# A change to a kernel

A Trainium2 kernel in raw Bass. Each change is traced through the code before it is run; then its result is given, and at the end why.

## The inputs

From the reference program:

~~~python
kernel_name = 'mk_xattn_ffn_d2_seqx_r4_0f9454'
~~~

The reference program's inputs, by name, type and shape:

~~~text
x: float32 [1, 2048, 256]
ctx_1024: float32 [1, 1601, 256]
L0_xattn_Wq: float32 [256, 128]
L0_xattn_Wk: float32 [256, 128]
L0_xattn_Wv: float32 [256, 128]
L0_xattn_Wo: float32 [128, 256]
L0_xattn_bo: float32 [256]
L0_xattn_Wfc: float32 [256, 256]
L0_xattn_ln_gamma: float32 [256]
L0_xattn_ln_beta: float32 [256]
L0_ffn_router_w: float32 [8, 256]
L0_ffn_expert_bias: float32 [8]
L0_ffn_w1: float32 [8, 512, 256]
L0_ffn_w3: float32 [8, 512, 256]
L0_ffn_w2: float32 [8, 256, 512]
L0_ffn_sw1: float32 [2, 512, 256]
L0_ffn_sw3: float32 [2, 512, 256]
L0_ffn_sw2: float32 [2, 256, 512]
L1_xattn_Wq_c: float32 [256, 256]
L1_xattn_bq_c: float32 [256]
L1_xattn_Wk_s: float32 [256, 256]
L1_xattn_bk_s: float32 [256]
L1_xattn_Wv_s: float32 [256, 256]
L1_xattn_bv_s: float32 [256]
L1_xattn_Wq_s: float32 [256, 256]
L1_xattn_bq_s: float32 [256]
L1_xattn_Wk_c: float32 [256, 256]
L1_xattn_bk_c: float32 [256]
L1_xattn_Wv_c: float32 [256, 256]
L1_xattn_bv_c: float32 [256]
L1_xattn_Wg: float32 [256, 512]
L1_xattn_bg: float32 [256]
L1_ffn_gate_W: float32 [8, 256]
L1_ffn_expert_W: float32 [8, 256, 256]
L1_ffn_out_W: float32 [256, 256]
~~~

## The kernel

This version passes the check below. Parts that the changes do not touch are left out, as marked.

~~~python
import concourse.bass as bass
from concourse import mybir
from contextlib import ExitStack
F32 = mybir.dt.float32
F32R = mybir.dt.float32r
I32 = mybir.dt.int32
ALU = mybir.AluOpType
ACT = mybir.ActivationFunctionType
AX = mybir.AxisListType.X
ds = bass.ds
P = 128
D = 256
DC = D // P
S = 2048
NT = S // P
C = 1601
NC = -(-C // P)
CP = NC * P
HA = 128
E = 8
NSH = 2
F = 512
EPS = 1e-5
BIG = 3.0e38
RT = 256
NR = (2 * S + E * (RT - 1)) // RT
def pairs(eng, n, body):
    main = (n - 2) // 2 * 2
    if main > 0:
        with eng.Fori(0, main // 2) as j:
            body(j * 2, 0, True)
            body(j * 2 + 1, 1, True)
    for i in range(main, n):
        body(i, i % 2, i + 2 < n)
def fours(eng, n, body):
    with eng.Fori(0, n // 4 - 1) as j:
        for q in range(4):
            body(j * 4 + q, q, True)
    for q in range(4):
        body(n - 4 + q, q, False)
def pairs3(eng, n, body):
    main = (n - 3) // 2 * 2
    with eng.Fori(0, main // 2) as j:
        body(j * 2, 0, 4)
        body(j * 2 + 1, 1, 4)
    for i in range(main, n):
        body(i, i % 2, n - i)
def turns(eng, n, body):
    for i in range(2, n):
        body(i, i % 2, i < n - 1)
def mm3(pe, out, wh, wl, xh, xl, first, last):
    pe.matmul(out, wh, xh, start=first, stop=False)
    pe.matmul(out, wh, xl, start=False, stop=False)
    return pe.matmul(out, wl, xh, start=False, stop=last)
def build(nc, A, out):
    top = ExitStack()
    with top:
        def sb(ctx, name, shape, dt=F32):
            return ctx.enter_context(nc.sbuf_tensor(name, shape, dt))
        def split_pair(ctx, name, shape):
            return sb(ctx, name + "_hi", shape, F32R), sb(ctx, name + "_lo", shape, F32R)
        banks = [top.enter_context(nc.psum_tensor(f"bank{i}", [P, 512], F32)) for i in range(0, 4)]
        wide = top.enter_context(nc.psum_tensor("wide", [P, 4 * 512], F32))
        X = sb(top, "X", [P, NT * D])
        ident = sb(top, "ident", [P, P])
        MV = sb(top, "MV", [P, 2 * NT])
        RSTD = sb(top, "RSTD", [P, NT])
        SHIFT = sb(top, "SHIFT", [P, NT])
        mhalf = sb(top, "mhalf", [P, NT])
        stats = sb(top, "stats", [P, 6 * NT])
        rows = sb(top, "rows", [P, 9 * D])
        GAMMA, BETA, BFC, BV_S, BV_C, BG = (rows[:, j * D:(j + 1) * D] for j in range(6))
        BIASE = rows[:, 6 * D:6 * D + E]
        cols = sb(top, "cols", [P, 16])
        BO, BQC, BKS, BQS, BKC = (cols[:, 2 * j:2 * j + 2] for j in range(5))
        CT_hi, CT_lo = split_pair(top, "CT", [P, DC, CP])
        free_sems = [nc.alloc_semaphore(f"signal{i}") for i in range(140)]
        scattered, gathered, stored_results = (nc.alloc_semaphore(n) for n in ("scattered", "gathered", "stored_results"))
        def sems(ctx, names):
            got = [free_sems.pop(0) for _ in names.split()]
            def give_back():
                for s in got:
                    nc.gpsimd.sem_clear(s)
                free_sems.extend(got)
            ctx.callback(give_back)
            return got
        waiting_loads = []
        def start_loads(sp):
            for dst, dram, sem in waiting_loads:
                sp.dma_start(dst, dram.rearrange("(c p) n -> p c n", p=P)).then_inc(sem, 16)
            waiting_loads.clear()
        def blk_loads(blk, then=None):
            if waiting_loads or then:
                @blk.sync
                def _(sp):
                    start_loads(sp)
                    if then:
                        then(sp)
        def row_statistics(dve, src, st):
            def partial(g):
                for i in range(4 * g, 4 * g + 4):
                    dve.bn_stats(out=stats[:, 6 * i:6 * i + 6], in_=src[:, D * i:D * i + D]).then_inc(st, 1)
            partial(0)
            for g in range(NT // 4):
                if g + 1 < NT // 4:
                    partial(g + 1)
                dve.wait_ge(st, 8 * g + 4)
                for i in range(4 * g, 4 * g + 4):
                    dve.bn_aggr(out=MV[:, 2 * i:2 * i + 2], in_=stats[:, 6 * i:6 * i + 6]).then_inc(st, 1)
        def inverse_deviations(pool, st, ve, rs):
            for g in range(NT // 4):
                four = RSTD[:, 4 * g:4 * g + 4]
                pool.wait_ge(st, min(8 * g + 12, 2 * NT))
                pool.tensor_scalar(four, MV[:, 8 * g + 1:8 * g + 8:2], EPS, None, ALU.add).then_inc(ve, 1)
                pool.wait_ge(ve, g + 1)
                pool.tensor_tensor(four, four, mhalf[:, 0:4], ALU.pow).then_inc(rs, 1)
        def shifts(dve):
            return dve.scalar_tensor_tensor(out=SHIFT[:, :], in0=MV[:, 0::2], scalar=-1.0, in1=RSTD[:, :], op0=ALU.mult,
                                            op1=ALU.mult)
        def request(ctx, tag, spec, until_split=None):
            total = sum(kc * n for kc, n in spec.values())
            if until_split is None:
                raw = sb(ctx, tag + "raw", [P, total])
            hi, lo = split_pair(ctx, tag, [P, total])
            if until_split is not None:
                raw = sb(until_split, tag + "raw", [P, total])
            loaded = sems(ctx, " ".join(f"{tag}ld{j}" for j in range(len(spec))))
            at, off = {}, 0
            for (name, (kc, n)), sem in zip(spec.items(), loaded):
                r, h, l = (t[:, off:off + kc * n].rearrange("p (c n) -> p c n", c=kc) for t in (raw, hi, lo))
                waiting_loads.append((r, A[name], sem))
                at[name] = (h, l, r, sem)
                off += kc * n
            return at
        def split_now(tag, *groups):
            with ExitStack() as ctx:
                hi_done, lo_done = sems(ctx, f"{tag}hi {tag}lo")
                blk = ctx.enter_context(nc.Block())
                items = [m for g in groups for m in g.values()]
                blk_loads(blk)
                @blk.scalar
                def _(act):
                    for j, (hi, lo, raw, loaded) in enumerate(items):
                        act.wait_ge(loaded, 16)
                        act.activation(hi, raw, ACT.Copy).then_inc(hi_done, 1)
                @blk.vector
                def _(dve):
                    for j, (hi, lo, raw, loaded) in enumerate(items):
                        dve.wait_ge(hi_done, j + 1)
                        dve.tensor_tensor(lo, raw, hi.bitcast(F32), ALU.subtract).then_inc(lo_done, 1)
        def transpose_pass(tag, n, kc, source, products, evac, on_pool=None):
            with ExitStack() as ctx:
                t_in = sb(ctx, tag + "tin", [P, 2, kc, P])
                s_hi, s_lo = split_pair(ctx, tag + "slot", [P, 2, kc, P])
                fi, td, hd, ld, md, de = sems(ctx, " ".join(tag + s for s in "fi td hd ld md de".split()))
                blk = ctx.enter_context(nc.Block())
                blk_loads(blk)
                if on_pool:
                    blk.gpsimd(on_pool)
                @blk.vector
                def _(dve):
# ... lines 162 to 208 left out
        def request_shared(ctx, tag, e, raw):
            loaded = sems(ctx, f"{tag}ld1 {tag}ld3 {tag}ld2")
# ... lines 211 to 214 left out
        def shared_expert(tag, raw, loads, XT_hi, XT_lo, on_pool=None, after=None):
            NB, FC, TB = S // 512, F // P, 4
            W = DC * F * 2 + FC * D
            with ExitStack() as ctx:
# ... lines 219 to 222 left out
                (whi, wlo, hd, sd, gd, ghi, glo, yd, yf) = sems(
# ... lines 224 to 326 left out
        def routed_experts(table, rows_in, rows_out):
# ... lines 328 to 331 left out
            with ExitStack() as ctx:
# ... lines 333 to 340 left out
                (l0, l1, l2, xl0, xl1, td, xhi, xlo, whi, w0, w1, w2, hd, sd, gd, ghi, glo, yd, ye, ysf) = sems(
# ... lines 342 to 376 left out
                def _(pool):
                    pool.sem_inc(ysf, 2)
                    def store(j, par, half, first):
                        pool.wait_ge(ye, j + 1 + 1)
                        pool.wait_ge(yd, 1)
                        pool.dma_start(rows_out[ds(j * RT, RT), :].rearrange("(t p) d -> p t d", p=P),
                                       ys[:, par, :].rearrange("p (t d) -> p t d", d=D)).then_inc(stored_results, 16)
                        pool.wait_ge(stored_results, 16 * (j + 1))
# ... lines 385 to 517 left out
        def ingest(tag, XT_hi, XT_lo, keep=None, statistics=True):
            with ExitStack() as ctx:
                xn = keep if keep is not None else sb(ctx, tag + "xn", [P, 4 * D])
                t_in = sb(ctx, tag + "tin", [P, 4 * D]) if keep is not None else xn
                st, ve, rs, ns, xe, xo, td, hd, ld, kd = sems(
# ... lines 523 to 585 left out
        def static_pass(tag, n, src_hi, src_lo, products, act_evac, dve_evac, by_pairs=None, on_sync=None):
            with ExitStack() as ctx:
                md, ae, de, pmd, pae, pde = sems(ctx, " ".join(tag + x for x in "md ae de pmd pae pde".split()))
# ... lines 589 to 623 left out
        def attention(tag, nq, Q_hi, Q_lo, Wq_hi, Wq_lo, bq, kc, scale, nk, nk_cols, K_hi, K_lo, V_hi, V_lo, vw,
# ... lines 625 to 628 left out
            with ExitStack() as ctx:
# ... lines 630 to 638 left out
                (s_done, t_done, pv_done, q_done, thi, tlo, qhi, qlo, mx, exp_done, o_free, f_act, chain, inv_done) = sems(
# ... lines 640 to 840 left out
        def first_attention(Q_hi, Q_lo, scale, K_hi, K_lo, V_hi, V_lo, wof, router, Fx, XT_hi, XT_lo, LG, on_sync):
# ... lines 842 to 846 left out
            with ExitStack() as ctx:
# ... lines 848 to 858 left out
                (s_done, t_done, pv_done, thi, tlo, mx, exp_done, f_act, chain, inv_done) = sems(
                    ctx, " ".join("a0" + s for s in "s t pv thi tlo mx ex fa ch iv".split()))
                (with_beta, summed, cx_high, cx_split, joined, added, stat1, inv1, normal1, scaled, residual, stat2, inv2,
                 normal2, turned, high_done, low_done, logits_done, kept) = sems(
# ... lines 863 to 1109 left out
        def row_logits(tag, W, XT_hi, XT_lo, LG, bias):
            wh, wl, raw, loaded = W
            NB = S // 512
            with ExitStack() as ctx:
                by_expert = sb(ctx, tag + "by_expert", [E, S])
                wd, lgd, cpd, tpd = sems(ctx, " ".join(tag + s for s in "wd lgd cpd tpd".split()))
# ... lines 1116 to 1147 left out
        def moe_phase(ph, w12, pos, table, XT_hi, XT_lo, XN, LG, raw, loaded):
            rows_out = nc.dram_tensor("routed_results", (NR * RT, D), F32, kind="Internal").ap()
            with ExitStack() as ctx:
# ... lines 1151 to 1163 left out
                ones = sb(ctx, "ones", [P, P])
                ones_r = sb(ctx, "ones_r", [P, P], F32R)
                below = sb(ctx, "below", [P, P], F32R)
                rk, ch, xp, pm = sems(ctx, "rk rch rxp rpm")
                blk = ctx.enter_context(nc.Block())
                def wide3(t, n=NT):
                    return t.unsqueeze(2).to_broadcast([P, n, E])
                @blk.gpsimd
                def _(pool):
                    pool.iota(ranki[:, :, :], pattern=[[0, NT], [-1, E]], base=E, channel_multiplier=0).then_inc(rk, 1)
                    pool.iota(limi[:, :, :], pattern=[[0, E], [RT, E]], base=0, channel_multiplier=0).then_inc(rk, 1)
                    pool.iota(tli[:, :, :], pattern=[[1, NR + 1], [0, E]], base=0, channel_multiplier=0).then_inc(rk, 1)
                    pool.memset(ones[:, :], 1.0).then_inc(rk, 1)
                    pool.wait_ge(rk, 4)
                    pool.affine_select(out=below[:, :], in_=ones[:, :], compare_op=ALU.is_gt, fill=0.0, base=0,
                                       pattern=[[1, P]], channel_multiplier=-1).then_inc(rk, 1)
                @blk.scalar
                def _(act):
                    act.wait_ge(rk, 4)
                    act.activation(ones_r[:, :], ones[:, :], ACT.Copy).then_inc(pm, 1)
                    act.wait_ge(xp, 1)
                    act.activation(ex[:, :], dd[:, :], ACT.Exp).then_inc(xp, 1)
                @blk.tensor
                def _(pe):
                    pe.wait_ge(rk, 5)
                    pe.wait_ge(pm, 2)
                    m = chosen[:, :, :].rearrange("p i e -> p (i e)")
                    pe.matmul(banks[0][:, 0:NT * E], below[:, :], m, start=True, stop=True)
                    pe.matmul(banks[1][:, 0:NT * E], ones_r[:, :], m, start=True, stop=True).then_inc(pm, 1)
                @blk.vector
                def _(dve):
                    count = [0]
                    def link(ins):
                        count[0] += 1
                        ins.then_inc(ch, 1)
                        dve.wait_ge(ch, count[0])
                    def first_of_largest(logits, m, oh):
                        link(dve.reduce_max(m[:, :], logits, AX))
                        link(dve.tensor_tensor(t3[:, :, :], logits, wide3(m[:, :]), ALU.is_equal))
                        link(dve.tensor_tensor(t3[:, :, :], t3[:, :, :], rank[:, :, :], ALU.mult))
                        link(dve.reduce_max(tm[:, :], t3[:, :, :], AX))
                        link(dve.tensor_tensor(oh[:, :, :], rank[:, :, :], wide3(tm[:, :]), ALU.is_equal))
                    dve.wait_ge(rk, 5)
                    link(dve.tensor_copy(rank[:, :, :], ranki[:, :, :]))
                    link(dve.tensor_copy(lim[:, :, :], limi[:, :, :]))
                    link(dve.tensor_copy(tl[:, :, :], tli[:, :, :]))
                    first_of_largest(LG[:, :, :], m1, oh1)
                    link(dve.scalar_tensor_tensor(out=LG2[:, :, :], in0=oh1[:, :, :], scalar=-BIG, in1=LG[:, :, :],
                                                  op0=ALU.mult, op1=ALU.add))
                    first_of_largest(LG2[:, :, :], m2, oh2)
                    dve.tensor_tensor(dd[:, :], m2[:, :], m1[:, :], ALU.subtract).then_inc(xp, 1)
                    dve.wait_ge(pm, 1)
                    dve.tensor_tensor(chosen[:, :, :], oh1[:, :, :], oh2[:, :, :], ALU.add).then_inc(pm, 1)
                    dve.wait_ge(xp, 2)
                    link(dve.tensor_scalar(tm[:, :], ex[:, :], 1.0, None, ALU.add))
                    link(dve.reciprocal(w12[:, 0, :], tm[:, :]))
                    link(dve.tensor_tensor(w12[:, 1, :], ex[:, :], w12[:, 0, :], ALU.mult))
                    dve.wait_ge(pm, 3)
                    link(dve.memset(before[:, 0, :], 0.0))
                    for i in range(1, NT):
                        link(dve.tensor_tensor(before[:, i, :], before[:, i - 1, :], banks[1][:, (i - 1) * E:i * E],
                                               ALU.add))
                    link(dve.tensor_tensor(count_e[:, :], before[:, NT - 1, :], banks[1][:, (NT - 1) * E:NT * E], ALU.add))
                    link(dve.tensor_tensor(cmp8[:, :, :], wide3(count_e[:, :], E), lim[:, :, :], ALU.is_gt))
                    link(dve.reduce_sum(tiles_e[:, :], cmp8[:, :, :], AX))
                    link(dve.memset(first_e[:, 0:1], 0.0))
                    for e in range(1, E):
                        link(dve.tensor_tensor(first_e[:, e:e + 1], first_e[:, e - 1:e], tiles_e[:, e - 1:e], ALU.add))
                    link(dve.tensor_tensor(end_e[:, :], first_e[:, :], tiles_e[:, :], ALU.add))
                    link(dve.tensor_tensor(before[:, :, :], before[:, :, :],
                                           banks[0][:, 0:NT * E].rearrange("p (i e) -> p i e", e=E), ALU.add))
                    link(dve.scalar_tensor_tensor(out=slot[:, :, :], in0=first_e[:, :].unsqueeze(1).to_broadcast([P, NT, E]),
                                                  scalar=float(RT), in1=before[:, :, :], op0=ALU.mult, op1=ALU.add))
                    for k, oh in enumerate((oh1, oh2)):
                        link(dve.tensor_tensor(t3[:, :, :], oh[:, :, :], slot[:, :, :], ALU.mult))
                        link(dve.reduce_sum(tm[:, :], t3[:, :, :], AX))
                        link(dve.tensor_copy(pos[:, k, :], tm[:, :]))
                    link(dve.tensor_tensor(tl[:, :, :], end_e[:, :].unsqueeze(1).to_broadcast([P, NR + 1, E]),
                                           tl[:, :, :], ALU.is_le))
                    link(dve.reduce_sum(te[:, :], tl[:, :, :], AX))
                    link(dve.tensor_scalar(te[:, :], te[:, :], float(E - 1), None, ALU.min))
                    link(dve.tensor_copy(table[:, :], te[:, :]))
            (weighed,) = sems(ph, "weighed")
# ... lines 1247 to 1252 stand in the diff
            shared_expert("s0", raw, loaded, XT_hi, XT_lo, on_pool=scatter)
            loaded = request_shared(ph, "s1", E + 1, raw)
            routed_experts(table, rows_in, rows_out)
            with ExitStack() as s_ex:
                back = sb(s_ex, "back", [P, 2, NT, D])
# ... lines 1258 to 1263 stand in the diff
                    pool.wait_ge(gathered, 16 * 2 * NT)
                    for k in range(2):
                        for i in range(NT):
                            pool.tensor_scalar(back[:, k, i, :], back[:, k, i, :], w12[:, k, i:i + 1], None,
                                               ALU.mult).then_inc(weighed, 1)
                def combine(dve, done, n):
                    dve.wait_ge(done, n)
                    for k in range(2):
                        dve.wait_ge(weighed, (k + 1) * NT)
                        for i in range(0, NT, 4):
                            x = X[:, i * D:(i + 4) * D].rearrange("p (i d) -> p i d", d=D)
                            m = dve.tensor_tensor(x, x, back[:, k, i:i + 4, :], ALU.add)
                        if k == 0:
                            m.then_inc(done, 1)
                            dve.wait_ge(done, n + 1)
                shared_expert("s1", raw, loaded, XT_hi, XT_lo, on_pool=gather, after=combine)
        def first_row(i):
            return max(0, (2 * C * P * i + C - S) // (2 * S))
        def last_row(i):
            return min(C - 1, (2 * C * (P * i + P - 1) + C - S) // (2 * S) + 1)
        def tail(ctx, Ks, Vs, C2S, tent, touching, tent_at, raw, loaded):
            AW = D + E
            def views(k, v):
                return (k[:, 0, 0:1024].rearrange("p (c n) -> p c n", c=2 * DC),
                        k[:, 0, 1024:2048].rearrange("p (c n) -> p c n", c=2 * DC),
                        k[:, 1, 0:512].rearrange("p (c n) -> p c n", c=DC),
                        k[:, 1, 512:512 + DC * AW].rearrange("p (c n) -> p c n", c=DC),
                        k[:, 1, 1152:1152 + DC * D].rearrange("p (c n) -> p c n", c=DC),
                        v[:, 0:4, :].rearrange("p a (c n) -> p (a c) n", n=P).rearrange("p (r c) n -> p r c n", r=2),
                        v[:, 4:6, :].rearrange("p r (c n) -> p r c n", n=P))
            g_hi, e_hi, o_hi, ea_hi, eb_hi, gin_hi, xt_hi = views(Ks[0], Vs[0])
            g_lo, e_lo, o_lo, ea_lo, eb_lo, gin_lo, xt_lo = views(Ks[1], Vs[1])
            rawg, rawe, rawo, rawl = (raw[n] for n in ("L1_xattn_WgT", "expert01", "L1_ffn_out_WT", "L1_ffn_gate_WT"))
            ldg, lde, ldo, ldl = (loaded[n] for n in ("L1_xattn_WgT", "expert01", "L1_ffn_out_WT", "L1_ffn_gate_WT"))
            inter = sb(ctx, "inter", [P, 2, D])
            dif = sb(ctx, "dif", [P, 2, D])
            gl = sb(ctx, "gl", [P, 2, D])
            xn = sb(ctx, "xn3", [P, 2, D])
            mx, sm, cn, sc = (sb(ctx, n, [P, 2, 2]) for n in ("mx3", "sm3", "cn3", "sc3"))
            ex, pr, over = (sb(ctx, n, [P, 2, E]) for n in ("ex3", "pr3", "over3"))
            (w_high, w_low, ew_done, ew_high, ew_low) = sems(ctx, "w_high w_low ew_done ew_high ew_low")
            (between, copied, mixed, turned, in_high, in_low, gated, biased, squashed, moved, stat, inv, normal, x_turned,
             x_high, x_low, produced, soft, exped, added, out_done, stored) = sems(
                ctx, "between copied mixed turned in_high in_low gated biased squashed moved stat inv normal x_turned "
                     "x_high x_low produced soft exped added out_done stored")
            bI, bT, bG, bX = banks
            bA, bB = (wide[:, 0:512], wide[:, 1024:1536]), (wide[:, 512:1024], wide[:, 1536:2048])
            blk = ctx.enter_context(nc.Block())
            def tile(i):
                return slice(i * D, (i + 1) * D)
            def two(t):
                return t.rearrange("p (c n) -> p c n", c=DC)
            @blk.sync
            def _(sp):
                for i in range(NT):
                    sp.wait_ge(out_done, i + 1)
                    sp.dma_start(out[0, i * P:(i + 1) * P, :], X[:, tile(i)]).then_inc(stored, 16)
                sp.wait_ge(stored, 16 * NT)
            @blk.tensor
            def _(pe):
                def interpolate(i):
                    if i:
                        pe.wait_ge(copied, i)
                    for r in touching[i]:
                        t = tent[:, tent_at[i, r]:tent_at[i, r] + P]
                        x = slice(r * P, (r + 1) * P)
                        pe.matmul(two(bI[:, 0:D]), t, CT_hi[:, :, x], start=r == touching[i][0], stop=False)
                        m = pe.matmul(two(bI[:, 0:D]), t, CT_lo[:, :, x], start=False, stop=r == touching[i][-1])
                    m.then_inc(between, 1)
                def turn(i):
                    if i:
                        pe.wait_ge(in_low, i)
                    for c in range(DC):
                        pe.transpose(bT[:, c * P:(c + 1) * P], C2S[:, i * D + c * P:i * D + (c + 1) * P], ident[:, :])
                    pe.wait_ge(copied, i + 1)
                    for c in range(DC):
                        m = pe.transpose(bT[:, D + c * P:D + (c + 1) * P], inter[:, i % 2, c * P:(c + 1) * P], ident[:, :])
                    m.then_inc(turned, 1)
                def gate(i):
                    if i == 0:
                        pe.wait_ge(w_low, 1)
                    else:
                        pe.wait_ge(biased, i)
                    pe.wait_ge(in_low, i + 1)
# ... lines 1348 to 1588 left out
        def cross_phase():
            with ExitStack() as ph:
                C2S = sb(ph, "C2S", [P, NT * D])
                with ExitStack() as mid:
# ... lines 1593 to 1657 left out
                    (q_loaded,) = sems(mid, "q_loaded")
# ... lines 1659 to 1666 left out
                    for name, kc, n in (("L1_xattn_WgT", 2 * DC, D), ("expert01", 2 * DC, D), ("L1_ffn_out_WT", DC, D),
                                        ("L1_ffn_gate_WT", DC, E)):
                        late_at[name] = late[:, off:off + kc * n].rearrange("p (c n) -> p c n", c=kc)
                        (late_loaded[name],) = sems(mid, name + "_loaded")
                        waiting_loads.append((late_at[name], A[name], late_loaded[name]))
                        off += kc * n
                    tent_step, rows_high, rows_split = sems(mid, "tent_step rows_high rows_split")
# ... lines 1674 to 1712 left out
        with ExitStack() as ph:
            w12 = sb(ph, "w12", [P, 2, NT])
            pos = sb(ph, "pos", [P, 2, NT], mybir.dt.uint32)
            table = sb(ph, "table", [P, NR + 1], I32)
            LG = sb(ph, "LG", [P, NT, E])
            XT_hi, XT_lo = split_pair(ph, "XT0", [P, DC, S])
            Fx = sb(ph, "Fx", [P, NT * D])
            shared_raw = sb(ph, "sraw", [P, 2 * DC * F + F // P * D])
            p0 = ph.enter_context(ExitStack())
# ... lines 1722 to 1733 left out
            with ExitStack() as ctx:
                raw = sb(ctx, "raw0", [P, 2080])
                ctf = sb(ctx, "ctf", [P, DC, CP])
                ldw, ldc, ldx, ldv, ldb, hi, lo, z, mh, pd, idn, aa, st, ve, rs = sems(
# ... lines 1738 to 1861 left out
            (cleared,) = sems(at, "cleared")
            loaded = request_shared(ph, "s0", E, shared_raw)
# ... lines 1864 to 1873 left out
            moe_phase(ph, w12, pos, table, XT_hi, XT_lo, Fx, LG, shared_raw, loaded)
# ... lines 1875 to 1903 left out
~~~

## The check

Each version is built for the chip and then run in the instruction-level simulator with its race detector on. The run must end, and the outputs must be finite and agree with the reference within bounds. A version can fail by a data race, a semaphore race, a deadlock, NaN or inf, wrong values, a read of memory that it has not written, or a refusal by the build. The simulator fills memory that was never written with NaN and refuses most reads of bytes that still belong to an earlier tile.

## Change 1, to the kernel above

~~~diff
--- before.py
+++ after.py
@@ -1247,6 +1247,8 @@
             def scatter(pool):
                 for k in range(2):
                     for i in range(NT):
+                        if k * NT + i >= 2:
+                            pool.wait_ge(scattered, 16 * (k * NT + i - 1))
                         pool.indirect_dma_start(rows_in[:, :], bass.IndirectOffsetOnAxis(ap=pos[:, k, i:i + 1], axis=0),
                                                 XN[:, i * D:(i + 1) * D], None).then_inc(scattered, 16)
                 pool.wait_ge(scattered, 16 * 2 * NT)
@@ -1258,6 +1260,8 @@
                 def gather(pool):
                     for i in range(NT):
                         for k in range(2):
+                            if 2 * i + k >= 2:
+                                pool.wait_ge(gathered, 16 * (2 * i + k - 1))
                             pool.indirect_dma_start(back[:, k, i, :], None, rows_out[:, :],
                                                     bass.IndirectOffsetOnAxis(ap=pos[:, k, i:i + 1], axis=0))\
                                 .then_inc(gathered, 16)
~~~

### Trace

1. The diff has two hunks.
   - Hunk 1, `scatter(pool)`: before DMA number n = `k * NT + i`, for n >= 2, adds `pool.wait_ge(scattered, 16 * (n - 1))`. It touches semaphore `scattered`, with `rows_in`, `XN` and `pos` around it.
   - Hunk 2, `gather(pool)`: before DMA number n = `2 * i + k`, for n >= 2, adds `pool.wait_ge(gathered, 16 * (n - 1))`. It touches semaphore `gathered`, with `back`, `rows_out` and `pos` around it.
   - No tile, shape, operand or allocation changes.

2. Counts for hunk 1. NT = 2048 / 128 = 16, so there are 32 DMAs, n = 0..31, each with `.then_inc(scattered, 16)`.
   - n = 0 and n = 1 issue with no wait.
   - n = 2 (k=0, i=2) waits for 16. DMAs 0 and 1 have been issued, for a possible total of 32.
   - n = 16 (k=1, i=0) waits for 240. Sixteen have been issued, for a possible 256.
   - n = 31 waits for 480. Thirty-one have been issued, for a possible 496.
   - The closing `pool.wait_ge(scattered, 16 * 2 * NT)` waits for 512, the whole total.

3. Can any wait starve? Each threshold is 16 below what has already been issued, and `scattered` comes from its own `nc.alloc_semaphore`, outside the recycled `free_sems`. The DMAs themselves need nothing later from the pool queue. Every threshold is reached, so hang is excluded for hunk 1.

4. Does the threshold identify one set of increments? At n = 2 the wait is for 16, while DMA 0 and DMA 1 are both in flight on the same semaphore. The intent is "DMA 0 has finished". The Trainium skill's DMA page says a DMA's 16 is made of separate +1 writes by up to 16 engines that finish independently. It also says that with two DMAs in flight on one semaphore, a wait for the earlier one's count can be filled by the later one's early completions. So 16 may be, for example, 10 from DMA 0 and 6 from DMA 1, or all 16 from DMA 1.

5. Does the shared pool queue order the two? The same page states that two DMAs through the same engine are not ordered in their writes, and nothing orders DMAs across the 16 engines. The wait before n = 2 is the first added one, so nothing earlier drains DMA 0 before DMA 1 is issued. The ambiguity stands.

6. Later trips: at n = 3 the wait is for 32, with 48 issued. Even granting that 16 of the first 32 arrived at n = 2, the 32 can come from different mixtures of DMAs 0, 1 and 2. The same holds at n = 16 (240 of 256) and at n = 31 (480 of 496). Only the final 512 equals everything issued and is unambiguous.

7. How does this differ from the waits already printed? In `store`, `pool.wait_ge(stored_results, 16 * (j + 1))` follows the single newest DMA, so it equals the issued total. In `tail`, `sp.wait_ge(stored, 16 * NT)` is also the total. `request` takes one semaphore per load. The partial counts in `row_statistics` (`8 * g + 4`) are increments of compute instructions on one strict-FIFO engine. None is a partial wait over several outstanding DMAs; the added ones are.

8. Is data exposed by it? The scatters read distinct `XN` tiles and write rows chosen by `pos`; no added wait releases a buffer for reuse. The use of `rows_in` comes after the 512 wait. Values would therefore still be right, and a data race does not follow. The fault lies in the semaphore alone.

9. Hunk 2: gather n = 2 (i=1, k=0) waits for `gathered` >= 16 with two outstanding; n = 31 waits for 480 with 496 issued. The structure is identical. Destinations `back[:, k, i, :]` are distinct, and the multiplications follow the full wait `16 * 2 * NT`. It has the same ambiguity, and is met later since `gather` runs under "s1".

10. Weighing: no new bytes, no build issue, no hang, no wrong value. The added throttles are waits that different increments can meet, first at scatter n = 2 on every schedule in structure. The remaining doubt is whether the detector treats DMAs of one pool queue as finishing in order. The forecast is a semaphore race on `scattered`.

Verdict before the run: it fails with a semaphore race (chance of passing: 17 in 100).

### Result

The version failed with a semaphore race.

~~~text
SemaphoreRace: Pool (I-3790) waits for semaphore $240 scattered >= 16, which can be met by Pool (I-3784) (incremented it to 16) and also by Pool (I-3787) (incremented it to 32): on hardware the wait may pass after either.
~~~

## Trying a fix

Step 4 found it. Pool I-3790 is the added wait `scattered` >= 16 before n = 2; I-3784 and I-3787 are likely DMAs 0 and 1, both outstanding. A wait must cover every increment issued, so each pair drains before the next; step 9 names `gathered`'s same slip.

~~~diff
--- before.py
+++ after.py
@@ -1248,6 +1248,6 @@
                 for k in range(2):
                     for i in range(NT):
-                        if k * NT + i >= 2:
-                            pool.wait_ge(scattered, 16 * (k * NT + i - 1))
+                        if k * NT + i >= 2 and (k * NT + i) % 2 == 0:
+                            pool.wait_ge(scattered, 16 * (k * NT + i))
                         pool.indirect_dma_start(rows_in[:, :], bass.IndirectOffsetOnAxis(ap=pos[:, k, i:i + 1], axis=0),
                                                 XN[:, i * D:(i + 1) * D], None).then_inc(scattered, 16)
@@ -1261,6 +1261,6 @@
                     for i in range(NT):
                         for k in range(2):
-                            if 2 * i + k >= 2:
-                                pool.wait_ge(gathered, 16 * (2 * i + k - 1))
+                            if 2 * i + k >= 2 and k == 0:
+                                pool.wait_ge(gathered, 16 * (2 * i + k))
                             pool.indirect_dma_start(back[:, k, i, :], None, rows_out[:, :],
                                                     bass.IndirectOffsetOnAxis(ap=pos[:, k, i:i + 1], axis=0))\
~~~

Before each even n from 2 to 30 the wait is for 16 * n, exactly what DMAs 0 to n - 1 add, so no subset can meet it and later increments come after it. At most two DMAs stay outstanding, as the change intended, though in pairs instead of a sliding window. The closing 512 is unchanged, and no semaphore or byte is added. The small risk is a hidden use of either semaphore in a left-out line. Chance of passing: 95 in 100.

The patched version passed the check.

The run confirms that waits equal to everything issued end the report; it was not run on a chip. The patch cures the fault and adds more order than needed: an even n also waits for n - 1, so the sliding window of two becomes pairs. "A wait must cover every increment issued" is too broad: an increment ordered after the wait, or after the counted increments, may stay uncounted. The `gathered` hunk was not tested alone.

## Why change 1 failed

The rule is in the message and in the Trainium skill's DMA page: the engines that carry a DMA post their +1 increments independently, so a count below the total of the outstanding DMAs names none of them. Before the change, each of the two semaphores had one printed wait, the closing one for 512, which equals all that its 32 DMAs add.

On a chip the added wait could pass before the first scatter has landed. Yet no printed line reuses memory on the strength of a partial wait: the scatters only read their `XN` sources, the `back` slices are distinct, and the 512 wait covers all. From the printed lines only the throttle would be loosened; this was not run on a chip.

The trace in hindsight. The forecast was right. Steps 4 and 5 decided it, and both hold. Step 8 is loose in one word: the `XN` tiles are distinct only within one `k`, since the scatters of `k` = 0 and `k` = 1 read the same 16 tiles; they only read them, so nothing is exposed. Step 8 rests partly on left-out code for the readers of `rows_in`, though the 512 wait is printed. The result settles the doubt in step 10 for this wait: the checker does not take the increments of these two DMAs of one pool queue as ordered. The same ambiguity in `gather`, step 9, was never reported, since the check stopped at the scatter. The patched version lacks it, because its gather waits before each even n for `16 * (2 * i + k)`, the whole count issued.

To carry over. When a throttle is added to a stream of DMAs, compare each wait with the total issued so far on that semaphore: a smaller threshold with several DMAs outstanding names no particular one, unless the increments it leaves uncounted are ordered after the wait or after the counted ones. Waiting for the whole total in batches cures that, and one semaphore per in-flight slot does so while keeping a sliding window.
